# A change to a kernel

A Trainium2 kernel in Tile for eight cores. Each change is traced through the code before it is run; then its result is given, and at the end why.

## The inputs

From the reference program:

~~~python
kernel_name = 'mk_hybrid_d1_jaxref_r4_dce767'
_drawn_inputs = setup_float32
def setup_float32(seed: int=0):
    np.random.seed(seed)
    _w = jnp.asarray
    def _L0_attn_a_setup():
        import jax, jax.numpy as jnp
        import numpy as np
        B, L, D, H = (8, 1024, 256, 16)
        DK = D // H
        key = jax.random.key(0)
        x = jax.random.normal(key, (B, L, D), dtype=jnp.float32)
        return {'x': x}
    _L0_attn_a_in = _L0_attn_a_setup()
    def _L0_attn_b_setup():
        import jax, jax.numpy as jnp
        import numpy as np
        import math
        B, T, C = (4, 512, 256)
        H, DQK, DV = (16, 64, 64)
        key = jax.random.key(0)
        k1, k2, k3, k4, k5 = jax.random.split(key, 5)
        x_q = jax.random.normal(k1, (B, T, C), dtype=jnp.float32)
        w_q = jax.random.normal(k2, (H, DQK, C), dtype=jnp.float32) / math.sqrt(C)
        w_k = jax.random.normal(k3, (H, DQK, C), dtype=jnp.float32) / math.sqrt(C)
        w_v = jax.random.normal(k4, (H, DV, C), dtype=jnp.float32) / math.sqrt(C)
        w_o = jax.random.normal(k5, (DV * H, C), dtype=jnp.float32) / math.sqrt(C)
        return {'x_q': x_q, 'w_q': w_q, 'w_k': w_k, 'w_v': w_v, 'w_o': w_o}
    _L0_attn_b_in = _L0_attn_b_setup()
    def _L0_ffn_setup():
        import jax, jax.numpy as jnp
        import numpy as np
        NUM_EXPERTS = 8
        EXPERT_CAPACITY = 2.0
        DIM = 256
        HIDDEN_DIM = 1024
        key = jax.random.key(0)
        k_x, k_g, k_w1, k_w2 = jax.random.split(key, 4)
        n, t, d, f, e = (8, 256, DIM, HIDDEN_DIM, NUM_EXPERTS)
        x = jax.random.normal(k_x, (n, t, d), dtype=jnp.float32)
        gate_w = jax.random.normal(k_g, (e, d), dtype=jnp.float32) * 0.02
        w1 = jax.random.normal(k_w1, (e, d, f), dtype=jnp.float32) * 0.02
        w2 = jax.random.normal(k_w2, (e, f, d), dtype=jnp.float32) * 0.02
        return {'x': x, 'gate_w': gate_w, 'w1': w1, 'w2': w2}
    _L0_ffn_in = _L0_ffn_setup()
    _d = {'L0_attn_a_x': _L0_attn_a_in['x'], 'L0_attn_b_w_q': _L0_attn_b_in['w_q'], 'L0_attn_b_w_k': _L0_attn_b_in['w_k'], 'L0_attn_b_w_v': _L0_attn_b_in['w_v'], 'L0_attn_b_w_o': _L0_attn_b_in['w_o'], 'L0_ffn_gate_w': _L0_ffn_in['gate_w'], 'L0_ffn_w1': _L0_ffn_in['w1'], 'L0_ffn_w2': _L0_ffn_in['w2']}
    _x0 = _d['L0_attn_a_x']
    _d['L0_attn_a_x'] = jax.random.normal(jax.random.fold_in(jax.random.key(0), 1), (4, 1024, 256), dtype=_x0.dtype)
    del _x0
    return _d
def setup_float32(seed=0):
    import zlib
    import numpy as np
    out = dict(_drawn_inputs(seed))
    spreads = {}
    factors = {}
    for name, (base, spread) in spreads.items():
        noise = np.random.default_rng([zlib.crc32(name.encode()), seed]).standard_normal(out[name].shape)
        drawn = base * np.exp(spread * noise) if base else spread * noise
        out[name] = jnp.asarray(drawn.astype(out[name].dtype))
    for name, factor in factors.items():
        out[name] = (out[name] * factor).astype(out[name].dtype)
    return out
def setup_inputs():
    return {k: jnp.asarray(v).astype(jnp.bfloat16) for k, v in setup_float32(0).items()}
~~~

## The kernel

This version passes the check below. Parts that the changes do not touch are left out, as marked.

~~~python
import numpy as np
from concourse import bass, mybir, masks
import concourse.tile as tile
from concourse.libnrt import (
    PhysicalAddress,
    get_dma_mask_from_physical,
    logical_to_physical_core_id,
)
F32 = mybir.dt.float32
BF16 = mybir.dt.bfloat16
F16 = mybir.dt.float16
U16 = mybir.dt.uint16
I32 = mybir.dt.int32
ALU = mybir.AluOpType
ACTF = mybir.ActivationFunctionType
AX = mybir.AxisListType
POOL = mybir.EngineType.Pool
PI = float(np.pi)
GROUPS = [list(range(8))]
K = 256
NT = 8
NG = 16
ROUNDS = 5
def input_shard_spec():
    b = ("core_a", "core_b")
    return {
        "L0_attn_a_x": (b, None, None),
        "L0_attn_b_w_q": ("hbm", None, None),
        "L0_attn_b_w_k": ("hbm", None, None),
        "L0_attn_b_w_v": ("hbm", None, None),
        "L0_attn_b_w_o": ("hbm", None),
        "L0_ffn_w1": ("hbm", None, None),
        "L0_ffn_w2": ("hbm", None, None),
    }
def phys_of(logical, node_id_4):
    return logical_to_physical_core_id(logical, node_id_4 & 1, trn_type="TRN2")
class Kern:
    def __init__(self, tc, ins, outs):
        self.tc, self.nc, self.ins, self.out = tc, tc.nc, ins, outs[0]
        self.turn = 0
# ... lines 41 to 72 left out
    def rsqrt(self, out, var, n):
        nc = self.nc
        v = self.sm.tile([128, n], F32, name="rs_v")
        nc.vector.tensor_scalar(out=v[:], in0=var, scalar1=1e-5, scalar2=None, op0=ALU.add)
        nc.gpsimd.tensor_tensor(out=out, in0=v[:], in1=self.mhalf[:, 0:n], op=ALU.pow)
    def norm_state(self):
        return (
            self.sm.tile([128, NT, 6], F32, name="ln_st"), self.sm.tile([128, NT, 2], F32, name="ln_mv"),
            self.sm.tile([128, NT], F32, name="ln_rstd"), self.sm.tile([128, NT], F32, name="ln_nb"),
        )
    def norm_stats(self, L, blk, blocks):
        nc = self.nc
        st, mv, rstd, _ = L
        lo, hi = blocks[0], blocks[-1] + 1
        for b in blocks:
            nc.vector.bn_stats(out=st[:, b, :], in_=blk(b))
            nc.vector.bn_aggr(out=mv[:, b, :], in_=st[:, b, :])
        self.rsqrt(rstd[:, lo:hi], mv[:, lo:hi, 1], hi - lo)
    def norm_apply(self, L, blk, xn, blocks, on_act):
        nc = self.nc
        st, mv, rstd, nb = L
        if on_act:
            lo, hi = blocks[0], blocks[-1] + 1
            nc.vector.scalar_tensor_tensor(
                out=nb[:, lo:hi], in0=mv[:, lo:hi, 0], scalar=-1.0, in1=rstd[:, lo:hi], op0=ALU.mult, op1=ALU.mult
            )
        for b in blocks:
            if on_act:
                nc.scalar.activation(
                    out=xn[:, b, :], in_=blk(b), func=ACTF.Identity, scale=rstd[:, b : b + 1], bias=nb[:, b : b + 1]
                )
            else:
                nc.vector.tensor_scalar(
                    out=xn[:, b, :], in0=blk(b), scalar1=mv[:, b, 0:1], scalar2=rstd[:, b : b + 1],
                    op0=ALU.subtract, op1=ALU.mult,
                )
    def norm_chunk(self, L, blk, xn, blocks):
        self.norm_stats(L, blk, blocks[0:2])
        self.norm_apply(L, blk, xn, blocks[0:2], True)
        self.norm_stats(L, blk, blocks[2:4])
        self.norm_apply(L, blk, xn, blocks[2:4], False)
    def transpose_chunk(self, xn, blocks, dst, tag):
        nc = self.nc
        runs = [[0, 4]] if blocks[3] - blocks[0] == 3 else [[0, 2], [2, 4]]
        for c in range(2):
            ps = self.psum.tile([128, 1024], BF16, name="ps_xt", tag=tag, bufs=2)
            for j, b in enumerate(blocks):
                nc.tensor.transpose(ps[:, j * 128 : j * 128 + 128], xn[:, b, c * 128 : c * 128 + 128], self.ident[:])
            for lo, hi in runs:
                (nc.vector.tensor_copy if c == 0 else nc.scalar.copy)(
                    dst(c, blocks[lo], blocks[hi - 1] + 1), ps[:, lo * 128 : hi * 128]
                )
    def ps1(self, name, dtype=F32, tag=None):
        if tag is None:
            self.turn ^= 1
            tag = "ab"[self.turn]
        return self.psum.tile([128, 512] if dtype == F32 else [128, 1024], dtype, name=name, tag=tag, bufs=2)
    def ps2(self, name, shape):
        return self.psum.tile(shape, F32, name=name, tag="two", bufs=2)
    def warm(self, n, tag="two"):
        if n:
            ps = self.ps2("ps_warm", [128, 1024]) if tag == "two" else self.ps1("ps_warm", tag=tag)
            for _ in range(n):
                self.nc.tensor.matmul(
                    ps[:, 0:512], lhsT=self.ones[:], rhs=self.ones[:].unsqueeze(1).to_broadcast([128, 4, 128]),
                    start=True, stop=True, skip_group_check=True,
                )
    def setup(self):
        nc, ins = self.nc, self.ins
        cp = self.const
        self.x = cp.tile([128, NT, 256], BF16, name="x")
# ... lines 144 to 152 left out
        self.gw = cp.tile([8, 256], BF16, name="gw")
        nc.sync.dma_start(out=self.gw[0:4, :], in_=gw[bass.ds(half_sp * 4, 4), :])
        nc.sync.dma_start(out=self.gw[4:8, :], in_=gw[bass.ds(4 - half_sp * 4, 4), :])
        self.ident = cp.tile([128, 128], BF16, name="ident")
        masks.make_identity(nc, self.ident[:])
        self.ones = cp.tile([128, 128], BF16, name="ones")
        nc.vector.memset(self.ones[:], 1.0)
        self.mhalf = cp.tile([128, NT], F32, name="mhalf")
        nc.vector.memset(self.mhalf[:], -0.5)
        self.upper = cp.tile([128, 128], BF16, name="upper")
# ... lines 163 to 166 left out
        it = cp.tile([128, 16], I32, name="iota_i")
        nc.gpsimd.iota(it[:], pattern=[[1, 16]], base=0, channel_multiplier=0)
        self.iota16 = cp.tile([128, 16], F16, name="iota16")
        nc.vector.tensor_copy(self.iota16[:], it[:, 0:16])
        ip = cp.tile([128, 12], I32, name="iota_p")
# ... lines 172 to 174 left out
        self.tok2 = cp.tile([128, NT], F16, name="tok2")
        nc.vector.tensor_copy(self.tok2[:], ip[:, 0:8])
        self.pidx = cp.tile([128, 2], F32, name="pidx")
        nc.vector.tensor_copy(self.pidx[:], ip[:, 8:10])
        iq = cp.tile([16, 128], I32, name="iota_q")
        nc.gpsimd.iota(iq[:].rearrange("m (a k) -> m a k", k=16), pattern=[[0, 8], [1, 16]], base=0, channel_multiplier=0)
        self.rep = cp.tile([16, 128], F16, name="rep")
        nc.vector.tensor_tensor(out=self.rep[:], in0=iq[:], in1=ip[0:16, 10:11].to_broadcast([16, 128]), op=ALU.is_equal)
        nc.vector.tensor_scalar(out=ip[:, 11:12], in0=ip[:, 10:11], scalar1=4, scalar2=None, op0=ALU.arith_shift_right)
        self.sel8 = cp.tile([128, 8], F32, name="sel8")
        nc.vector.tensor_tensor(out=self.sel8[:], in0=it[:, 0:8], in1=ip[:, 11:12].to_broadcast([128, 8]), op=ALU.is_equal)
        nc.vector.tensor_scalar(out=self.sel8[:], in0=self.sel8[:], scalar1=1.0 / 1024, scalar2=None, op0=ALU.mult)
        self.head2 = cp.tile([128, 128], BF16, name="head2")
# ... lines 188 to 190 left out
        self.grid0 = cp.tile([128, 4, NG], F32, name="grid0")
# ... lines 192 to 195 left out
        same = cp.tile([64, 4, NG], F32, name="same")
        first = cp.tile([64, 1], F32, name="first")
        pk = cp.tile([64, 2], I32, name="pk")
        ek = cp.tile([64, 4, NG], I32, name="ek")
# ... lines 200 to 206 left out
        self.wsel = cp.tile([64, ROUNDS, 4, NG], BF16, name="wsel")
        row = cp.tile([64, 4, NG], F32, name="selrow")
# ... lines 209 to 216 left out
        self.gT = cp.tile([128, 2, 8], BF16, name="gT")
        ps = self.ps1("ps_g", BF16)
# ... lines 219 to 221 left out
    def load_weights(self, after):
        nc, ins, cp = self.nc, self.ins, self.const
        self.wraw = self.act.tile([128, 3, 4, 256], BF16, name="wraw", tag="P")
        self.wo = cp.tile([128, 4, 256], BF16, name="wo")
        self.w1 = cp.tile([128, 4, 2, 1024], BF16, name="w1")
        self.w2 = cp.tile([128, 4, 8, 256], BF16, name="w2")
        q = nc.sync
        def load(dst, first, src):
            nc.gpsimd.tensor_copy(first, after)
            q.dma_start(out=dst, in_=src)
# ... lines 232 to 240 left out
    def transpose_weights(self, i):
        nc, cp = self.nc, self.const
        if i == 0:
            self.wT = cp.tile([128, 3, 2, 512], BF16, name="wT")
        if i < 3:
            ps = self.psum.tile([128, 1024], BF16, name="ps_w", tag="two", bufs=2)
            for c in range(2):
                for a in range(4):
                    nc.tensor.transpose(
                        ps[:, c * 512 + a * 128 : c * 512 + a * 128 + 128],
                        self.wraw[:, i, a, c * 128 : c * 128 + 128], self.ident[:],
                    )
            nc.scalar.copy(self.wT[:, i].rearrange("p c f -> p (c f)"), ps[:])
    def stage_a(self):
        nc, tc = self.nc, self.tc
        x = self.x
        L = self.norm_state()
        _, mv, rstd, _ = L
        xblk = lambda b: x[:, b, :]
        xn = self.act.tile([128, NT, 256], BF16, name="xn_a", tag="xn", bufs=2)
        hs = self.sm.tile([128, 4, 8, 16], F32, name="hs", bufs=1)
# ... lines 262 to 267 left out
        mp = self.sm.tile([128, 4, 16], F32, name="mp")
# ... lines 269 to 275 left out
        mall = self.const.tile([128, 8, 64], F32, name="mall")
# ... lines 277 to 286 left out
        m2 = self.sm.tile([128, 2, 2, 64], F32, name="m2")
        nc.vector.tensor_tensor(out=m2[:], in0=mav[:, 0:2], in1=mav[:, 2:4], op=ALU.add)
        mb = self.sm.tile([128, 2, 64], BF16, name="mb")
# ... lines 290 to 293 left out
        mT = self.act.tile([16, 8, 128], BF16, name="mT")
# ... lines 295 to 299 left out
        ab = self.act.tile([128, 4, 1024], BF16, name="ab", tag="b8a")
        s2 = self.act.tile([128, 4, 1024], BF16, name="s2", tag="b8b")
        nm = self.sm.tile([128, 2, 4], F32, name="nm")
# ... lines 303 to 311 left out
        for i in range(4):
            nc.vector.tensor_tensor_reduce(
                out=s2[:, i, :], in0=ab[:, i, :], in1=ab[:, i, :], scale=1.0, scalar=0.0, op0=ALU.mult, op1=ALU.max,
                accum_out=nm[:, 0, i : i + 1],
            )
# ... lines 317 to 319 left out
        es = self.sm.tile([128, 4], F32, name="es")
        ri = self.sm.tile([128, 4], F32, name="ri")
        eT = self.act.tile([128, 8, 512], BF16, name="eT", tag="b8c")
        for i in range(4):
            nc.scalar.activation(
                out=ab[:, i, :], in_=s2[:, i, :], func=ACTF.Exp, bias=nm[:, 1, i : i + 1],
                accum_out=es[:, i : i + 1],
            )
            nc.vector.reciprocal(ri[:, i : i + 1], es[:, i : i + 1])
        x1 = [self.act.tile([128, 2, 2, 256], BF16, name="x1_%d" % q) for q in range(2)]
        blk = lambda b: x1[b % 4 // 2][:, b // 4, b % 2, :]
        def turn(i):
            ps = self.ps1("ps_eT", BF16, tag="a")
            for j in range(NT):
                nc.tensor.transpose(ps[:, j * 128 : j * 128 + 128], ab[:, i, j * 128 : j * 128 + 128], self.ident[:])
            nc.vector.tensor_copy(eT[:, :, i * 128 : i * 128 + 128], ps[:].rearrange("p (j t) -> p j t", j=8))
        self.warm(14)
        turn(0)
        for q in range(2):
            x1o = self.act.tile([128, 2, 256], BF16, name="x1o_%d" % q)
            for i in (2 * q, 2 * q + 1):
                if i < 3:
                    turn(i + 1)
                po = self.ps1("ps_o", tag="b")
                for j in range(NT):
                    nc.tensor.matmul(
                        po[:, 0:256], lhsT=eT[:, j, i * 128 : i * 128 + 128], rhs=xn[:, j, :], start=j == 0, stop=j == NT - 1
                    )
                nc.vector.scalar_tensor_tensor(
                    out=x1o[:, i % 2, :], in0=po[:, 0:256], scalar=ri[:, i : i + 1], in1=x[:, i, :], op0=ALU.mult, op1=ALU.add
                )
            def plan(rank, q=q, x1o=x1o):
                dst = x1[q][:, rank % 2]
                return [(rank, dst, x1o[:]), (rank ^ 1, dst, x1o[:])]
            self.send(plan, [x1[q][:]], [x1o[:]], 16, expected_ns=1200)
        for q in range(2):
            yield [2 * q, 2 * q + 1, 2 * q + 4, 2 * q + 5], blk, None
    def accs(self, tag):
        return [self.psum.tile([128, 512], F32, name="ps_acc%d" % i, tag=tag, bufs=2) for i in range(2)]
    def merge(self, acc, blocks, xr):
        nc = self.nc
        yb = self.act.tile([128, 4, 256], BF16, name="m_yb", tag="m_yb", bufs=2)
        yp = self.act.tile([128, 4, 256], BF16, name="m_yp", tag="m_yp", bufs=2)
        for i, copy in enumerate((nc.scalar.copy, nc.vector.tensor_copy)):
            copy(yb[:, 2 * i : 2 * i + 2, :].rearrange("p b d -> p (b d)"), acc[i][:])
        def add(src):
            for j in range(4):
                o = j % 2 * 256
                nc.tensor.matmul(
                    acc[j // 2][:, o : o + 256], lhsT=self.ident[:], rhs=src(j), start=False, stop=True,
                    skip_group_check=True,
                )
        self.send(lambda r: [(r ^ 1, yp[:], yb[:])], [yp[:]], [yb[:]], 16, expected_ns=1200)
        def blk(b):
            j = b - blocks[0]
            return acc[j // 2][:, j % 2 * 256 : j % 2 * 256 + 256]
        return lambda: add(lambda j: xr(blocks[j])), lambda: add(lambda j: yp[:, j, :]), (blocks, blk, acc)
    def normed(self, source, dst, name, tag="two"):
        nc = self.nc
        L = self.norm_state()
        xn = self.act.tile([128, NT, 256], BF16, name="xn_" + name, tag="xn", bufs=2)
        xb = self.act.tile([128, NT, 256], BF16, name="xb_" + name, tag="xb", bufs=2)
        xr = None
        for blocks, blk, acc in source:
            self.norm_chunk(L, blk, xn, blocks)
            self.transpose_chunk(xn, blocks, dst, tag)
            if acc is None:
                xr = blk
            else:
                for i in range(2):
                    b = blocks[2 * i]
                    nc.scalar.copy(xb[:, b : b + 2, :].rearrange("p b d -> p (b d)"), acc[i][:])
        return xr or (lambda b: xb[:, b, :])
    def ffn(self, source, lay, chunk_done=None):
        nc = self.nc
        xt = self.act.tile([128, 1024, 2], BF16, name="xt2", tag="xt")
        xr = self.normed(source, lambda c, lo, hi: xt[:, lo * 128 : hi * 128, c], "f%d" % lay, "two" if lay == 0 else "b")
        ps = self.ps1("ps_sc")
        for b in range(NT):
            for c in range(2):
                nc.tensor.matmul(
                    ps[:, b * 8 : b * 8 + 8], lhsT=xt[:, b * 128 : b * 128 + 128, c], rhs=self.gT[:, c, :],
                    start=c == 0, stop=c == 1,
                )
        sc = ps[:, 0:64].rearrange("p (b e) -> p b e", e=8)
        mx = self.sm.tile([128, NT], F32, name="g_mx")
        d = self.sm.tile([128, NT, 8], F32, name="g_d")
        sm = self.sm.tile([128, NT], F32, name="g_sm")
        p = self.sm.tile([128, NT, 4], F32, name="g_p")
        nc.vector.tensor_reduce(out=mx[:], in_=sc, axis=AX.X, op=ALU.max)
        nc.vector.tensor_tensor(out=d[:], in0=sc, in1=mx[:].unsqueeze(2).to_broadcast([128, NT, 8]), op=ALU.subtract)
        nc.scalar.activation(out=d[:], in_=d[:], func=ACTF.Exp)
        nc.vector.tensor_reduce(out=sm[:], in_=d[:], axis=AX.X, op=ALU.add)
        nc.vector.reciprocal(sm[:], sm[:])
# ... lines 414 to 416 left out
        pk = self.sm.tile([128, NT, 4], F32, name="g_pk")
        nc.gpsimd.tensor_scalar(out=pk[:], in0=p[:], scalar1=1024.0, scalar2=None, op0=ALU.mult)
        mk = self.sm.tile([128, NT, 4, NG], BF16, name="s_mk")
        pbc = p[:].unsqueeze(3).to_broadcast([128, NT, 4, NG])
        pth = self.ps1("ps_thr", tag="a")
        thr = self.grid0[:]
        for r in range(ROUNDS):
            nc.vector.tensor_tensor(out=mk[:], in0=pbc, in1=thr.unsqueeze(1).to_broadcast([128, NT, 4, NG]), op=ALU.is_ge)
            pc = self.ps1("ps_cnt", tag="b")
            for b in range(NT):
                nc.tensor.matmul(
                    pc[0:64, 0:1], lhsT=mk[:, b].rearrange("p e k -> p (e k)"), rhs=self.ones[:, 0:1],
                    start=b == 0, stop=b == NT - 1,
                )
            ge = self.sm.tile([64, 1], BF16, name="s_ge")
            nc.vector.tensor_scalar(out=ge[:], in0=pc[0:64, 0:1], scalar1=K - 0.5, scalar2=None, op0=ALU.is_ge)
            nc.tensor.matmul(
                pth[:, 0:64], lhsT=ge[:].to_broadcast([64, 128]), rhs=self.wsel[:, r].rearrange("p e k -> p (e k)"),
                start=r == 0, stop=True, skip_group_check=True,
            )
            if lay == 0:
                self.transpose_weights(r)
            thr = pth[:, 0:64].rearrange("p (e k) -> p e k", k=NG)
        lo = thr[:, :, 0]
        m8 = self.sm.tile([128, NT, 8], BF16, name="s_m8")
        bc = lambda a: a.unsqueeze(1).to_broadcast([128, NT, 4])
        nc.vector.scalar_tensor_tensor(
            out=m8[:, :, 0:4], in0=p[:], scalar=-float(NG) ** -ROUNDS, in1=bc(lo), op0=ALU.add, op1=ALU.is_ge
        )
        nc.vector.tensor_tensor(out=m8[:, :, 4:8], in0=p[:], in1=bc(lo), op=ALU.is_ge)
        nc.vector.tensor_tensor(out=m8[:, :, 4:8], in0=m8[:, :, 4:8], in1=m8[:, :, 0:4], op=ALU.subtract)
        pcs = self.ps1("ps_cs")
        m8f = m8[:].rearrange("p b e -> p (b e)")
        nc.tensor.matmul(pcs[:, 0:64], lhsT=self.upper[:], rhs=m8f, start=True, stop=False, skip_group_check=True)
        for s in range(1, NT):
# ... lines 452 to 454 left out
            )
        png = self.ps1("ps_ng")
        for b in range(NT):
            nc.tensor.matmul(png[:, 0:4], lhsT=self.ones[:], rhs=m8[:, b, 0:4], start=b == 0, stop=b == NT - 1)
        R = self.sm.tile([128, 4], F32, name="s_R")
        nc.vector.tensor_scalar(out=R[:], in0=png[:, 0:4], scalar1=-1.0, scalar2=float(K), op0=ALU.mult, op1=ALU.add)
        cs = pcs[:, 0:64].rearrange("p (b e) -> p b e", e=8)
        sl = self.sm.tile([128, NT, 4], F32, name="s_sl")
        kp = self.sm.tile([128, NT, 4], F32, name="s_kp")
        slb = self.sm.tile([128, NT, 4], BF16, name="s_slb")
        si = self.sm.tile([128, 3, NT, 4], I32, name="s_si")
# ... lines 466 to 474 left out
        A = self.sm.tile([128, NT, 4, 16], F16, name="s_A", bufs=1)
        B = self.sm.tile([128, NT, 4, 16], F16, name="s_B", bufs=1)
        BV = self.sm.tile([128, 2, NT, 4, 16], F16, name="s_BV", bufs=1)
        idx = self.sm.tile([128, 4, 16], U16, name="s_idx", bufs=1)
        ix16 = self.sm.tile([16, 4, 64], F16, name="s_ix16")
        xin = self.act.tile([128, 4 * K, 2], BF16, name="xin", tag="xin")
        GT = self.act.tile([128, 4, 2, 1024], BF16, name="GT", tag="GT")
        gs = self.sm.tile([128, 4, 2], F32, name="s_gs")
        gst = self.sm.tile([128, 4, 2, 8], F32, name="s_gst")
        i16 = self.iota16[:].unsqueeze(1).to_broadcast([128, NT * 2, 16]).rearrange("p (b e) k -> p b e k", e=2)
        def rows(e):
            pr = self.ps2("ps_row", [128, 1024])
            for b in range(NT):
                nc.tensor.matmul(
                    pr[:, b * 128 : b * 128 + 128], lhsT=slb[:, b, e : e + 1].to_broadcast([128, 128]),
                    rhs=self.ident[:], start=True, stop=True,
                )
            if e >= 2:
                return pr
            row = self.act.tile([128, 1024], BF16, name="row", tag="row", bufs=2)
            nc.scalar.copy(row[:], pr[:])
            return row
        def combine(e, row):
            for h in range(2):
                nc.vector.tensor_scalar(
                    out=GT[:, e, h, :], in0=row[:], scalar1=self.pidx[:, h : h + 1], scalar2=None, op0=ALU.is_equal
                )
        def onehot(dst, k, q):
            es = slice(2 * q, 2 * q + 2)
            nc.vector.tensor_tensor(
                out=dst[:, :, es], in0=si[:, k, :, es].unsqueeze(3).to_broadcast([128, NT, 2, 16]), in1=i16, op=ALU.is_equal
            )
        def tokens(q):
            es = slice(2 * q, 2 * q + 2)
            nc.vector.tensor_tensor(
                out=BV[:, 0, :, es], in0=B[:, :, es],
                in1=self.tok2[:].unsqueeze(2).unsqueeze(3).to_broadcast([128, NT, 2, 16]), op=ALU.mult,
            )
        def weights(q):
            es = slice(2 * q, 2 * q + 2)
            nc.gpsimd.tensor_tensor(
                out=BV[:, 1, :, es], in0=pk[:, :, es].unsqueeze(3).to_broadcast([128, NT, 2, 16]), in1=B[:, :, es],
                op=ALU.mult,
            )
        def slots_mm(k, q):
            po = self.ps1("ps_ix")
            for e in (2 * q, 2 * q + 1):
                for b in range(NT):
                    nc.tensor.matmul(
                        po[0:16, e * 16 : e * 16 + 16], lhsT=A[:, b, e, :], rhs=BV[:, k, b, e, :],
                        start=b == 0, stop=b == NT - 1,
                    )
            return po
        def slots_16(k, q, po):
            c = slice(q * 32, q * 32 + 32)
            nc.vector.tensor_copy(ix16[:, 2 * k + q, c], po[0:16, c])
        def slots_rep(k, q):
            pr = self.ps1("ps_ixr")
            nc.tensor.matmul(
                pr[:, 0:32], lhsT=self.rep[:], rhs=ix16[:, 2 * k + q, q * 32 : q * 32 + 32], start=True, stop=True
            )
            return pr
        def gather(q, pr):
            ix = idx[:, 2 * q : 2 * q + 2, :].rearrange("p e j -> p (e j)")
            nc.vector.tensor_copy(ix, pr[:, 0:32])
            nc.gpsimd.indirect_copy(xin[:, 2 * q * K : 2 * (q + 1) * K, :], xt[:], ix, True)
        def slot_weights(q, pr):
            g = gst[:, 2 * q : 2 * q + 2]
            nc.vector.tensor_tensor(
                out=g, in0=pr[:, 0:32].rearrange("p (e h j) -> p e h j", e=2, h=2),
                in1=self.sel8[:].unsqueeze(1).unsqueeze(2).to_broadcast([128, 2, 2, 8]), op=ALU.mult,
            )
            nc.vector.tensor_reduce(out=gs[:, 2 * q : 2 * q + 2, :], in_=g, axis=AX.X, op=ALU.add)
        h2 = self.act.tile([128, 4, 2, 256], BF16, name="h2", tag="h2")
        hTs = {}
        def up(e):
            hT = hTs[e] = self.act.tile([128, 8, K], BF16, name="hT", tag="hT", bufs=2)
            for f2 in range(4):
                ps = self.ps1("ps_h")
                for f in (2 * f2, 2 * f2 + 1):
                    for c in range(2):
                        nc.tensor.matmul(
                            ps[:, (f % 2) * K : (f % 2) * K + K], lhsT=self.w1[:, e, c, f * 128 : f * 128 + 128],
                            rhs=xin[:, e * K : e * K + K, c], start=c == 0, stop=c == 1,
                        )
                nc.scalar.activation(
                    out=hT[:, 2 * f2 : 2 * f2 + 2, :].rearrange("p f s -> p (f s)"), in_=ps[:], func=ACTF.Gelu
                )
        def down(e):
            hT = hTs[e]
            for s in range(2):
                ps = self.ps1("ps_h2")
                for f in range(8):
                    nc.tensor.matmul(
                        ps[:, 0:256], lhsT=hT[:, f, s * 128 : s * 128 + 128], rhs=self.w2[:, e, f, :],
                        start=f == 0, stop=f == 7,
                    )
                nc.vector.tensor_scalar(
                    out=h2[:, e, s, :], in0=ps[:, 0:256], scalar1=gs[:, e, s : s + 1], scalar2=None, op0=ALU.mult
                )
        with self.tc.manual_schedule(engines={mybir.EngineType.PE, mybir.EngineType.DVE}):
# ... lines 576 to 600 left out
            slot_weights(1, pr)
            combine(0, r0)
            combine(1, r1)
            up(0)
            r2 = rows(2)
            up(1)
            r3 = rows(3)
# ... lines 608 to 615 left out
        def scatter(b, out, first):
            for e in range(4):
                for s in range(2):
                    nc.tensor.matmul(
                        out, lhsT=GT[:, e, s, b * 128 : b * 128 + 128], rhs=h2[:, e, s, :],
                        start=first and e == 0 and s == 0, stop=e == 3 and s == 1, skip_group_check=True,
                    )
        if chunk_done is None:
            acc0, acc1 = self.accs("a"), self.accs("b")
            def half(q, acc, i):
                for j in (2 * i, 2 * i + 1):
                    o = j % 2 * 256
                    scatter(4 * q + j, acc[i][:, o : o + 256], j % 2 == 0)
# ... lines 629 to 639 left out
            yield out1
            return
        yb = self.act.tile([128, NT, 256], BF16, name="yb", tag="b8c")
        xy = self.act.tile([128, NT, 256], F32, name="xy", tag="b8a")
        for b2 in range(4):
            ps = self.ps1("ps_y")
            for j in range(2):
                scatter(2 * b2 + j, ps[:, j * 256 : j * 256 + 256], j == 0)
            nc.scalar.copy(yb[:, 2 * b2 : 2 * b2 + 2, :].rearrange("p b d -> p (b d)"), ps[:])
            for j in range(2):
                nc.vector.tensor_tensor(
                    out=xy[:, 2 * b2 + j, :], in0=ps[:, j * 256 : j * 256 + 256], in1=xr(2 * b2 + j), op=ALU.add
                )
            if b2 % 2:
                chunk_done(b2 // 2, yb, xy)
    def attention(self, source):
        nc = self.nc
        EN = mybir.EngineType
        xt = self.act.tile([128, 2, 1024], BF16, name="xt", tag="xt")
        xr = self.normed(source, lambda c, lo, hi: xt[:, c, lo * 128 : hi * 128], "b")
        qT = self.act.tile([128, 4, 1024], BF16, name="qT", tag="b8a")
        kT = self.act.tile([128, 4, 1024], BF16, name="kT", tag="b8b")
        v = self.act.tile([128, NT, 8, 65], BF16, name="v", tag="G")
        nc.gpsimd.memset(v[:, :, :, 64:65], 1.0)
        y = self.act.tile([128, NT, 512], BF16, name="y_at", tag="b8c")
        yT = self.act.tile([128, 4, 1024], BF16, name="yT_at", tag="GT")
        esc = self.sm.tile([128, 4], F32, name="a_esc", bufs=1)
        sqs = {}
        def qk_chunk(a, i, h, tag="b"):
            ps = self.ps1("ps_qk", tag=tag)
            for c in range(2):
                nc.tensor.matmul(
                    ps[:], lhsT=self.wT[:, i, c, a * 128 : a * 128 + 128], rhs=xt[:, c, h * 512 : h * 512 + 512],
                    start=c == 0, stop=c == 1,
                )
            t = (kT if i else qT)[:, a, h * 512 : h * 512 + 512]
            if a not in sqs:
                sqs[a] = self.act.tile([128, 2, 1024], BF16, name="sq", tag="sq", bufs=1)
            sq = sqs[a][:, i, h * 512 : h * 512 + 512]
            return ps, t, sq
        held = {}
        def qk_half(a, i, h, c):
            if c == 0:
                held[0] = self.ps1("ps_qk", tag="b")
            ps = held[0]
            nc.tensor.matmul(
                ps[:], lhsT=self.wT[:, i, c, a * 128 : a * 128 + 128], rhs=xt[:, c, h * 512 : h * 512 + 512],
                start=c == 0, stop=c == 1,
            )
            if c == 1:
                if a not in sqs:
                    sqs[a] = self.act.tile([128, 2, 1024], BF16, name="sq", tag="sq", bufs=1)
                t = (kT if i else qT)[:, a, h * 512 : h * 512 + 512]
                nc.vector.tensor_copy(t, ps[:])
                nc.gpsimd.tensor_tensor(out=sqs[a][:, i, h * 512 : h * 512 + 512], in0=t, in1=t, op=ALU.mult)
        oks = {}
        def norms(a):
            pn = self.ps1("ps_n", tag="b")
            hsel = self.head2[:].rearrange("p (u k) -> p u k", k=64)[:, :, 0]
            for b in range(NT):
                for i in range(2):
                    nc.tensor.matmul(
                        pn[:, 2 * b : 2 * b + 2], lhsT=sqs[a][:, i, b * 128 : b * 128 + 128], rhs=hsel,
                        start=i == 0, stop=i == 1,
                    )
            nm = self.sm.tile([128, 1], F32, name="a_nm")
            ok = oks[a] = self.sm.tile([128, 1], BF16, name="a_ok")
            nc.vector.tensor_reduce(out=nm[:], in_=pn[:, 0:16], axis=AX.X, op=ALU.max)
            nc.vector.tensor_scalar(out=ok[:], in0=nm[:], scalar1=480.0, scalar2=None, op0=ALU.is_le)
        def count(a):
            pc = self.ps1("ps_c", tag="b")
            nc.tensor.matmul(pc[:, 0:1], lhsT=self.ones[:], rhs=oks[a][:], start=True, stop=True)
            nc.vector.tensor_scalar(
                out=esc[:, a : a + 1], in0=pc[:, 0:1], scalar1=127.5, scalar2=0.125, op0=ALU.is_ge, op1=ALU.mult
            )
        def values(b, tag, copy):
            ps = self.ps1("ps_v", tag=tag)
            for c in range(2):
                nc.tensor.matmul(
                    ps[:], lhsT=xt[:, c, b * 128 : b * 128 + 128], rhs=self.wT[:, 2, c, :], start=c == 0, stop=c == 1
                )
            copy(v[:, b, :, 0:64], ps[:].rearrange("p (h d) -> p h d", h=8))
# ... lines 722 to 726 left out
        N, PER = len(steps), len(steps) // 4
        span = lambda th, sb: (max(sb * 128, th * 512), min(512, th * 512 + 512 - sb * 128))
        Es, pys = {}, {}
        def scores(i):
            hp, th, g, _, _ = steps[i]
            ps = self.ps2("ps_s", [128, 2, 512])
            E = Es[i] = self.act.tile([128, 2, 512], BF16, name="E", tag="E", bufs=6)
# ... lines 734 to 744 left out
        def mask(i):
            hp, th, g, _, _ = steps[i]
            o = 0
            for sb in g:
                if sb >= 4 * th:
                    nc.vector.tensor_tensor(
                        out=Es[i][:, :, o : o + 128], in0=Es[i][:, :, o : o + 128],
                        in1=self.upper[:].unsqueeze(1).to_broadcast([128, 2, 128]), op=ALU.mult,
                    )
                o += span(th, sb)[1]
        def combine(i):
            hp, th, g, first, last = steps[i]
            if first:
                pys[hp, th] = [self.ps1("ps_ya", tag="a"), self.ps1("ps_yb", tag="a")]
            py, E = pys[hp, th], Es.pop(i)
            for u in range(2):
                o = 0
                for n, sb in enumerate(g):
                    t0, w = span(th, sb)
                    tb0 = t0 // 128
                    for tb in range(tb0, tb0 + w // 128):
                        c, e = (tb - 4 * th) * 65, o + tb * 128 - t0
                        nc.tensor.matmul(
                            py[u][:, c : c + 65], lhsT=E[:, u, e : e + 128], rhs=v[:, sb, hp * 2 + u, :],
                            start=first and n == 0 and tb == tb0, stop=last, skip_group_check=True,
                        )
                    o += w
            if last:
                self.normalise(y, py, th, hp)
        def flag():
            okm = self.sm.tile([128, 1], BF16, name="a_okm")
            oki = self.sm.tile([1, 1], I32, name="a_oki")
            nc.vector.tensor_reduce(out=okm[:], in_=esc[:], axis=AX.X, op=ALU.min)
            ps = self.ps1("ps_ok", tag="b")
            nc.tensor.matmul(ps[0:1, 0:1], lhsT=okm[:], rhs=self.ones[:, 0:1], start=True, stop=True)
            nc.vector.tensor_scalar(out=oki[:], in0=ps[0:1, 0:1], scalar1=8.0, scalar2=None, op0=ALU.mult)
            return oki
        work = {}
        turn = lambda th, a: lambda: self.y_transposed(th, a, y, yT)
        put = lambda hp, j, f: work.setdefault(hp * PER + j, []).append(f)
        for b in range(4):
            put(0, b // 2, lambda b=b: values(b, "b", nc.vector.tensor_copy))
        slots = (
            [2, 2, 3, 3, 4, 4, 5, 5], [6, 7, 8, 9, 10, 11, 12, 13], [14, 15, 16, 17, 18, 19, 20, 21],
        )
        tests = (8, 16, 24)
        for a in range(1, 4):
            halves = [(i, h, c) for i, h in ((1, 1), (0, 1), (1, 0), (0, 0)) for c in range(2)]
            for n, (i, h, c) in zip(slots[a - 1], halves):
                put(0, n, lambda a=a, i=i, h=h, c=c: qk_half(a, i, h, c))
            put(0, tests[a - 1], lambda a=a: norms(a))
            put(0, tests[a - 1] + 1, lambda a=a: count(a))
            put(a, 0, turn(1, a - 1))
            put(a, 3, turn(0, a - 1))
        state = {}
        put(3, 1, lambda: state.update(oki=flag()))
        with self.tc.manual_schedule(engines={EN.PE, EN.DVE, EN.Activation}):
            warm = self.sm.tile([128, 1], F32, name="a_warm")
            nc.scalar.activation(out=warm[:], in_=xt[:, 0, 0:1], func=ACTF.Exp, scale=0.0)
            ch = [qk_chunk(0, i, h, tag) for i, h, tag in ((1, 1, "a"), (0, 1, "a"), (1, 0, "b"), (0, 0, "b"))]
            for n in (0, 2):
                for m in (n, n + 1):
                    if m % 2:
                        nc.scalar.activation(out=ch[m][2], in_=ch[m][0][:], func=ACTF.Square)
                    nc.vector.tensor_copy(ch[m][1], ch[m][0][:])
                nc.scalar.activation(out=ch[n][2], in_=ch[n][0][:], func=ACTF.Square)
            values(4, "a", nc.scalar.copy)
            values(5, "a", nc.scalar.copy)
            norms(0)
# ... lines 814 to 825 left out
            for i in range(when[N - 1] + 1):
# ... lines 827 to 835 left out
                if 1 <= i <= N:
                    mask(i - 1)
            def project(th, acc):
                for j in range(4):
                    b, o = 4 * th + j, j % 2 * 256
                    for a in range(4):
                        nc.tensor.matmul(
                            acc[j // 2][:, o : o + 256], lhsT=yT[:, a, b * 128 : b * 128 + 128], rhs=self.wo[:, a, :],
                            start=j % 2 == 0 and a == 0, stop=a == 3, skip_group_check=True,
                        )
# ... lines 846 to 864 left out
    def normalise(self, y, py, th, hp):
        nc = self.nc
        pvs = [p[:, 0:260].rearrange("p (b d) -> p b d", d=65) for p in py]
        rcs = [self.sm.tile([128, 4], F32, name="a_rc%d" % u) for u in range(2)]
        for pv, rc in zip(pvs, rcs):
            nc.vector.reciprocal(rc[:], pv[:, :, 64])
        for u, (pv, rc) in enumerate(zip(pvs, rcs)):
            h = hp * 2 + u
            nc.vector.tensor_tensor(
                out=y[:, 4 * th : 4 * th + 4, h * 64 : h * 64 + 64], in0=pv[:, :, 0:64],
                in1=rc[:].unsqueeze(2).to_broadcast([128, 4, 64]), op=ALU.mult,
            )
    def y_transposed(self, th, a, y, yT):
        nc = self.nc
        ps = self.ps1("ps_yT", BF16, tag="b")
        for b in range(4):
            nc.tensor.transpose(ps[:, b * 128 : b * 128 + 128], y[:, 4 * th + b, a * 128 : a * 128 + 128], self.ident[:])
        nc.vector.tensor_copy(yT[:, a, th * 512 : th * 512 + 512], ps[:, 0:512])
    def exact_attention(self, qT, kT, v, yT):
# ... lines 884 to 886 left out
        it = self.act.tile([128, 1024], I32, name="it_x", tag="xn", bufs=2)
        col = self.act.tile([128, 1024], F32, name="col_x", tag="P")
        tok = self.sm.tile([128, NT], F32, name="x_tok")
# ... lines 890 to 892 left out
        kx = self.act.tile([128, 1, 1024], BF16, name="k_x", tag="sq", bufs=1)
        vx = self.act.tile([128, NT, 2, 65], BF16, name="v_x", tag="xb", bufs=2)
        qx = self.sm.tile([128, 128], BF16, name="q_x")
        tx = self.sm.tile([128, 1], F32, name="t_x")
        yx = self.sm.tile([128, 128], BF16, name="y_x")
        mx = self.sm.tile([128, 2], F32, name="x_mx")
        with tc.For_i(0, 4) as hp:
            nc.vector.tensor_copy(kx[:], kT[:, bass.ds(hp, 1), :])
            nc.vector.tensor_copy(vx[:].rearrange("p b u d -> p b (u d)"), vf[:, :, bass.ds(hp * 130, 130)])
            with tc.For_i(0, NT) as tb:
                nc.vector.tensor_copy(qx[:], qf[:, bass.ds(hp * 1024 + tb * 128, 128)])
                nc.vector.tensor_copy(tx[:], tok[:, bass.ds(tb, 1)])
                for u in range(2):
# ... lines 906 to 909 left out
                    S = self.act.tile([128, 1024], F32, name="S_x", tag="xn", bufs=2)
# ... lines 911 to 919 left out
                    E = self.act.tile([128, 1024], BF16, name="E_x", tag="E", bufs=6)
# ... lines 921 to 924 left out
                    ET = self.act.tile([128, 1024], BF16, name="ET_x", tag="E", bufs=6)
# ... lines 926 to 932 left out
                    rc = self.sm.tile([128, 1], F32, name="x_rc")
# ... lines 934 to 940 left out
    def finish_chunk(self, c, yb, xy):
        nc = self.nc
        yp = self.act.tile([128, 2, 256], BF16, name="yp_f", tag="yp_f", bufs=2)
        fo = self.act.tile([128, 2, 256], BF16, name="fo", tag="fo", bufs=2)
        fin = self.act.tile([128, 8, 2, 256], BF16, name="fin", tag="G" if c else "P")
        b0 = 4 * c
        def plan(rank):
            h = (rank ^ 1) % 2
            return [(rank ^ 1, yp[:], yb[:, b0 + 2 * h : b0 + 2 * h + 2, :])]
# ... lines 950 to 974 left out
def kernel(tc, ins, outs):
    Kern(tc, ins, outs).run()
~~~

## The check

Each version is built for the chip and then run in the instruction-level simulator with its race detector on. The run must end, and the outputs must be finite and agree with the reference within bounds. A version can fail by a data race, a semaphore race, a deadlock, NaN or inf, wrong values, a read of memory that it has not written, or a refusal by the build. The simulator fills memory that was never written with NaN and refuses most reads of bytes that still belong to an earlier tile. Tile gives a tile its slot at its first write; tiles of one tag take their slots in the order in which the code first writes them, while other ready work may be reordered; a deadlock over slots is found when the kernel is built. The race detector takes semaphore waits and drains, with what follows from them, as order. Queue order serves between TensorE's matmuls and transposes, except in the row-tile case below; on another engine it does not order a compute instruction's write after an earlier compute instruction's read, whatever the distance. It also counts as data races, when nothing orders them, two engines on one PSUM bank and 32-partition quadrant, reads included; two matmuls from different row tiles of one tiling mode into one bank and quadrant; and two Pool instructions in which different Q7 cores both read or both write the same 16 partitions, the cores being counted from each operand's start partition. A wait on an engine's compute instruction covers its earlier compute instructions. Most reads of SBUF or PSUM bytes last written under another tensor's name are refused, padding included.

## Change 1, to the kernel above

~~~diff
--- before.py
+++ after.py
@@ -21,6 +21,7 @@
 NT = 8
 NG = 16
 ROUNDS = 5
+WAITS_A, WAITS_B, WAITS_C = (10, 8), (2, 4), (2, 8)
 def input_shard_spec():
     b = ("core_a", "core_b")
     return {
@@ -111,13 +112,17 @@
         self.norm_apply(L, blk, xn, blocks[0:2], True)
         self.norm_stats(L, blk, blocks[2:4])
         self.norm_apply(L, blk, xn, blocks[2:4], False)
-    def transpose_chunk(self, xn, blocks, dst, tag):
-        nc = self.nc
+    def transpose_chunk(self, xn, blocks, dst, tag, wait):
+        nc = self.nc
+        warm = self.warmer(tag)
+        warm(wait)
         runs = [[0, 4]] if blocks[3] - blocks[0] == 3 else [[0, 2], [2, 4]]
         for c in range(2):
             ps = self.psum.tile([128, 1024], BF16, name="ps_xt", tag=tag, bufs=2)
             for j, b in enumerate(blocks):
                 nc.tensor.transpose(ps[:, j * 128 : j * 128 + 128], xn[:, b, c * 128 : c * 128 + 128], self.ident[:])
+                if c == 0:
+                    warm(1)
             for lo, hi in runs:
                 (nc.vector.tensor_copy if c == 0 else nc.scalar.copy)(
                     dst(c, blocks[lo], blocks[hi - 1] + 1), ps[:, lo * 128 : hi * 128]
@@ -129,14 +134,15 @@
         return self.psum.tile([128, 512] if dtype == F32 else [128, 1024], dtype, name=name, tag=tag, bufs=2)
     def ps2(self, name, shape):
         return self.psum.tile(shape, F32, name=name, tag="two", bufs=2)
-    def warm(self, n, tag="two"):
-        if n:
-            ps = self.ps2("ps_warm", [128, 1024]) if tag == "two" else self.ps1("ps_warm", tag=tag)
+    def warmer(self, tag="two"):
+        ps = self.ps2("ps_warm", [128, 1024]) if tag == "two" else self.ps1("ps_warm", tag=tag)
+        def go(n):
             for _ in range(n):
                 self.nc.tensor.matmul(
                     ps[:, 0:512], lhsT=self.ones[:], rhs=self.ones[:].unsqueeze(1).to_broadcast([128, 4, 128]),
                     start=True, stop=True, skip_group_check=True,
                 )
+        return go
     def setup(self):
         nc, ins = self.nc, self.ins
         cp = self.const
@@ -333,7 +339,7 @@
             for j in range(NT):
                 nc.tensor.transpose(ps[:, j * 128 : j * 128 + 128], ab[:, i, j * 128 : j * 128 + 128], self.ident[:])
             nc.vector.tensor_copy(eT[:, :, i * 128 : i * 128 + 128], ps[:].rearrange("p (j t) -> p j t", j=8))
-        self.warm(14)
+        self.warmer()(14)
         turn(0)
         for q in range(2):
             x1o = self.act.tile([128, 2, 256], BF16, name="x1o_%d" % q)
@@ -374,15 +380,16 @@
             j = b - blocks[0]
             return acc[j // 2][:, j % 2 * 256 : j % 2 * 256 + 256]
         return lambda: add(lambda j: xr(blocks[j])), lambda: add(lambda j: yp[:, j, :]), (blocks, blk, acc)
-    def normed(self, source, dst, name, tag="two"):
+    def normed(self, source, dst, name, waits, then, tag="two"):
         nc = self.nc
         L = self.norm_state()
         xn = self.act.tile([128, NT, 256], BF16, name="xn_" + name, tag="xn", bufs=2)
         xb = self.act.tile([128, NT, 256], BF16, name="xb_" + name, tag="xb", bufs=2)
         xr = None
-        for blocks, blk, acc in source:
+        for (blocks, blk, acc), wait in zip(source, waits):
             self.norm_chunk(L, blk, xn, blocks)
-            self.transpose_chunk(xn, blocks, dst, tag)
+            self.transpose_chunk(xn, blocks, dst, tag, wait)
+            then(blocks)
             if acc is None:
                 xr = blk
             else:
@@ -393,14 +400,21 @@
     def ffn(self, source, lay, chunk_done=None):
         nc = self.nc
         xt = self.act.tile([128, 1024, 2], BF16, name="xt2", tag="xt")
-        xr = self.normed(source, lambda c, lo, hi: xt[:, lo * 128 : hi * 128, c], "f%d" % lay, "two" if lay == 0 else "b")
-        ps = self.ps1("ps_sc")
-        for b in range(NT):
-            for c in range(2):
-                nc.tensor.matmul(
-                    ps[:, b * 8 : b * 8 + 8], lhsT=xt[:, b * 128 : b * 128 + 128, c], rhs=self.gT[:, c, :],
-                    start=c == 0, stop=c == 1,
-                )
+        sc_tile = []
+        def gate(blocks):
+            if not sc_tile:
+                sc_tile.append(self.psum.tile([128, 512], F32, name="ps_sc", tag="b" if lay == 0 else "two", bufs=2))
+            for b in blocks:
+                for c in range(2):
+                    nc.tensor.matmul(
+                        sc_tile[0][:, b * 8 : b * 8 + 8], lhsT=xt[:, b * 128 : b * 128 + 128, c], rhs=self.gT[:, c, :],
+                        start=c == 0, stop=c == 1,
+                    )
+        xr = self.normed(
+            source, lambda c, lo, hi: xt[:, lo * 128 : hi * 128, c], "f%d" % lay, (WAITS_A if lay == 0 else WAITS_C),
+            gate, "two" if lay == 0 else "b",
+        )
+        ps = sc_tile[0]
         sc = ps[:, 0:64].rearrange("p (b e) -> p b e", e=8)
         mx = self.sm.tile([128, NT], F32, name="g_mx")
         d = self.sm.tile([128, NT, 8], F32, name="g_d")
@@ -418,6 +432,8 @@
         nc.gpsimd.tensor_scalar(out=pk[:], in0=p[:], scalar1=1024.0, scalar2=None, op0=ALU.mult)
         mk = self.sm.tile([128, NT, 4, NG], BF16, name="s_mk")
         pbc = p[:].unsqueeze(3).to_broadcast([128, NT, 4, NG])
+        warm = self.warmer()
+        warm(8)
         pth = self.ps1("ps_thr", tag="a")
         thr = self.grid0[:]
         for r in range(ROUNDS):
@@ -428,14 +444,14 @@
                     pc[0:64, 0:1], lhsT=mk[:, b].rearrange("p e k -> p (e k)"), rhs=self.ones[:, 0:1],
                     start=b == 0, stop=b == NT - 1,
                 )
+            warm(1)
             ge = self.sm.tile([64, 1], BF16, name="s_ge")
             nc.vector.tensor_scalar(out=ge[:], in0=pc[0:64, 0:1], scalar1=K - 0.5, scalar2=None, op0=ALU.is_ge)
             nc.tensor.matmul(
                 pth[:, 0:64], lhsT=ge[:].to_broadcast([64, 128]), rhs=self.wsel[:, r].rearrange("p e k -> p (e k)"),
                 start=r == 0, stop=True, skip_group_check=True,
             )
-            if lay == 0:
-                self.transpose_weights(r)
+            warm(2)
             thr = pth[:, 0:64].rearrange("p (e k) -> p e k", k=NG)
         lo = thr[:, :, 0]
         m8 = self.sm.tile([128, NT, 8], BF16, name="s_m8")
@@ -601,6 +617,11 @@
             slot_weights(1, pr)
             combine(0, r0)
             combine(1, r1)
+            if lay == 0:
+                for i in range(3):
+                    self.transpose_weights(i)
+            else:
+                self.warmer()(8)
             up(0)
             r2 = rows(2)
             up(1)
@@ -656,7 +677,6 @@
         nc = self.nc
         EN = mybir.EngineType
         xt = self.act.tile([128, 2, 1024], BF16, name="xt", tag="xt")
-        xr = self.normed(source, lambda c, lo, hi: xt[:, c, lo * 128 : hi * 128], "b")
         qT = self.act.tile([128, 4, 1024], BF16, name="qT", tag="b8a")
         kT = self.act.tile([128, 4, 1024], BF16, name="kT", tag="b8b")
         v = self.act.tile([128, NT, 8, 65], BF16, name="v", tag="G")
@@ -677,6 +697,16 @@
                 sqs[a] = self.act.tile([128, 2, 1024], BF16, name="sq", tag="sq", bufs=1)
             sq = sqs[a][:, i, h * 512 : h * 512 + 512]
             return ps, t, sq
+        def early(blocks):
+            h = blocks[0] // 4
+            for n, i in enumerate((1, 0)):
+                ps, t, sq = qk_chunk(0, i, h, "ab"[h])
+                if n:
+                    nc.scalar.activation(out=sq, in_=ps[:], func=ACTF.Square)
+                nc.vector.tensor_copy(t, ps[:])
+                if not n:
+                    nc.scalar.activation(out=sq, in_=ps[:], func=ACTF.Square)
+        xr = self.normed(source, lambda c, lo, hi: xt[:, c, lo * 128 : hi * 128], "b", WAITS_B, early)
         held = {}
         def qk_half(a, i, h, c):
             if c == 0:
@@ -801,13 +831,6 @@
         with self.tc.manual_schedule(engines={EN.PE, EN.DVE, EN.Activation}):
             warm = self.sm.tile([128, 1], F32, name="a_warm")
             nc.scalar.activation(out=warm[:], in_=xt[:, 0, 0:1], func=ACTF.Exp, scale=0.0)
-            ch = [qk_chunk(0, i, h, tag) for i, h, tag in ((1, 1, "a"), (0, 1, "a"), (1, 0, "b"), (0, 0, "b"))]
-            for n in (0, 2):
-                for m in (n, n + 1):
-                    if m % 2:
-                        nc.scalar.activation(out=ch[m][2], in_=ch[m][0][:], func=ACTF.Square)
-                    nc.vector.tensor_copy(ch[m][1], ch[m][0][:])
-                nc.scalar.activation(out=ch[n][2], in_=ch[n][0][:], func=ACTF.Square)
             values(4, "a", nc.scalar.copy)
             values(5, "a", nc.scalar.copy)
             norms(0)
~~~

### Trace

1. Hunks in order.
 - `WAITS_A, WAITS_B, WAITS_C`: pairs of counts.
 - `transpose_chunk`: opens a warm tile in `tag`, writes it `wait` times, then once after each of the four `c == 0` transposes.
 - `warm` becomes `warmer`: one tile, many calls; `stage_a` calls `self.warmer()(14)` in "two".
 - `normed`: `zip(source, waits)`, and `then(blocks)` before the `xb` copies.
 - `ffn`: `ps_sc` moves from alternating a/b to "b" (lay 0) or "two" (lay 1), filled per chunk by `gate`.
 - Rounds: a "two" warm tile with 8, 1 and 2 writes; `transpose_weights` leaves the loop.
 - Manual region: three `transpose_weights` (lay 0) or 8 warm matmuls (lay 1) before `up(0)`.
 - `attention`: `normed` moves below `qk_chunk`; `early` does head group 0's q/k chunks in "ab"[h]; the `ch` block goes.

2. PSUM total. Tag "a" is 2 x 2 KiB, "b" 2 x 2 KiB, "two" 2 x 4 KiB: 16 KiB, all eight banks. New tiles are `[128, 512]` or `[128, 1024]` F32 in existing tags, so no slot grows. `sc_tile` in "two" uses one bank of a two-bank slot. The space is unchanged.

3. Does the warm tile starve `transpose_chunk`? Chunk 0, tag "two": W takes slot 0 at `warm(wait)` (10, 2 or 2 times, never 0). `ps_xt` c=0 takes slot 1. PE emits T0, W, T1, W, T2, W, T3, W. `ps_xt` c=1 needs slot 0, and W's last write precedes it, so it is free by then. Chunk 1's W needs slot 1, released by `nc.vector.tensor_copy` of c=0; its c=0 tile needs slot 0, released by `nc.scalar.copy` of c=1. Neither copy waits on a later PE write. The cycle does not exist.

4. Do interleaved warm matmuls disturb the transposes? W and `ps_xt` are distinct live tiles, hence distinct banks. The Trainium skill's PSUM page says `first_mm` clears bits only in its own bank and quadrants. All writers are TensorE with 128-row operands, so no second row tile arises. W is never read, and `self.ones` is memset in `setup`.

5. Does `zip` truncate the source? `source` is the first argument: item 1, item 2, then `next(source)` is asked a third time before `waits`. The generator runs past its last `yield`, as in the old loop. With the arguments exchanged, any code after the last `yield` would have been lost; they are not.

6. `gate`, lay 0. Trip 1: blocks `[0,1,4,5]`; both `c` halves of `xt` for these are written by the two copies above (`runs` = [0,2],[2,4]). Matmuls go to columns 0..15 and 32..47. Trip 2: `[2,3,6,7]`, the other columns. Each b is a closed pair (`start=c == 0`, `stop=c == 1`); a later start clears bits of finished columns, not data. All 64 columns are written before `tensor_reduce` reads `sc`. Tag "b": the holders before it are `ps_o`, read by the DVE into `x1o`; the two rounds' `ps_cnt` tiles follow and the second needs `ps_sc` read by `g_mx` and `g_d`, both earlier on the path. Values and slots hold.

7. `gate`, lay 1, in "two". Question: do attention's accumulators hold "two"? Their allocation (lines 846-864) is left out. The surrounding lines give a hint: `transpose_chunk` used "b" here in the passing code, while `blk` reads the accumulators, so a pair filling "b" would have made those transposes wait for its readers. Whichever chunk owns "two" matters: if it is the first chunk, the release comes from the `xb` copies on ScalarE, which follow `then(blocks)` in code but depend on nothing `gate` writes. If it were the second while PE order is fixed, and its pair still had PE work behind `gate`, `gate` would wait for work behind it. `put(a, 0, turn(1, a - 1))` before `put(a, 3, turn(0, a - 1))` shows th=1 finishing first, while th=0 still needs both "a" slots for `ps_ya`/`ps_yb`; that makes "two" the likely home of the first chunk. The printed lines therefore show no cycle, though this is an inference, not a closing line.

8. `early`, slots. Chunk 0: h = 0, tag "a", two `ps_qk`. `acc0 = self.accs("a")` holds both "a" slots, and its last readers are the `xb` copies emitted after `then`. On ScalarE, code order is Square(ps) then copy(acc). A fixed ScalarE order would make Square wait for matmul, matmul for slot, slot for copy behind Square. The printed manual region in `ffn` names only PE and DVE and ends before `scatter`; attention's region with Activation opens after `normed`. So ScalarE is free to take the ready copies first. PE and DVE order alone does not close a loop: acc0's readers on DVE (`norm_apply`, `bn_stats`) precede. Chunk 1: h = 1, tag "b", acc1 likewise. Lines 629-639, where the first yield stands, are left out.

9. `early`, data. It reads `xt[:, c, h*512 : h*512+512]`, exactly the four blocks just copied. `wT` is written by the three `nc.scalar.copy` of step 11, earlier in code. The four (i, h) pairs of the removed `ch` all reappear: (1,0),(0,0),(1,1),(0,1), each with a `t` copy and a Square into `sqs[0]`. `norms(0)` reads all of that tile afterwards. ScalarE and VectorE read one bank of `ps`; Tile serialises a same-bank pair from two engines. `values(4, "a", ...)` takes "a" slots after these reads. Nothing is unwritten.

10. Moved memset of `v`. `attention` is a generator whose source is lazy, so `nc.gpsimd.memset(v[:, :, :, 64:65], 1.0)` is now issued before the source's code, perhaps before `stage_a`. It claims tag "G" from then on. Would anything want "G" meanwhile? The printed users are `v` and `fin` (chunk 1), and `fin` comes last. `qT`, `kT`, `y`, `yT` reuse b8a, b8b, b8c, GT but are first written later, after `ab`, `s2`, `eT`, `GT` are written in code, since slots go at first write. `stage_a` is partly left out; no printed tile takes "G".

11. `transpose_weights` in the manual region. Tiles in "two": `ps_w` 0, 1, 2; the third waits for the ScalarE copy of the first, and ScalarE is not in that set. `rows(0)` and `rows(1)` were copied to `row` on ScalarE, so their slots return; `rows(2)` follows. `i == 0` still creates `wT` first. `wraw` stays in "P" longer; the other printed "P" tiles, `col_x` and `fin`, come after. Lay 1's 8 warm matmuls take one "two" slot, with `sc_tile` already read.

12. Rounds. One warm tile W is written 8 + 5 x 3 = 23 times; nothing else in the loop takes "two". The `pth` accumulation chain across rounds sits in "a", so W's `start=True` leaves its bits alone. `rows(0)` takes the other slot, `rows(1)` W's after the loop. No hazard.

13. Turn parity. Dropping `ps1("ps_sc")` removes one toggle per `ffn`, so `ps_cs`, `ps_ng`, `ps_ix`, `ps_h` swap a and b. The only explicit holder nearby is `pth` in "a", read by `m8` before `pcs` is consumed; `pth` and `pcs` together fit in the two "a" slots. The swap is otherwise symmetric.

14. Remaining callers of the removed `self.warm` could only lie in left-out lines; the sole printed one, in `stage_a`, was converted.

15. Weighing. No printed line gives a race, an unwritten read or wrong values. The riskiest accesses are slot claims: `early` taking "a" while acc0 holds it, closed by the manual set `{PE, DVE}` leaving ScalarE free for `nc.scalar.copy(xb...)`, and `gate` taking "two" in lay 1, which rests on attention's allocation. If it fails, a slot deadlock is the likeliest form; the forecast is a pass.

Verdict before the run: it passes the check (chance of passing: 77 in 100).

### Result

The version passed the check.

## Why change 1 passed

A near version deadlocked:

~~~text
concourse.bass_interp.DeadlockException: Deadlock detected!
Tile ps_xt_3966 (needed by I-3967, InstMatmult from kernel.py::123) is waiting for a slot of tag 'b' of pool 'psum' (bufs=2); all of that tag's slots are held by ps_sc_3927, ps_warm_3957.
If the tiles on a line above must be live at the same time, raise bufs= for their tag or give some of them another tag.
Core 0, ins I-3968, InstMatmult from kernel.py::141 deadlocked waiting for instruction I-3967, InstMatmult from kernel.py::123 to start in instruction I-3968
Core 0, ins I-3969, InstMatmult from kernel.py::123 deadlocked waiting for instruction I-3968, InstMatmult from kernel.py::141 to start in instruction I-3969
[cut]
~~~

From that version to this one:

~~~diff
--- before.py
+++ after.py
@@ -404,5 +404,5 @@
         def gate(blocks):
             if not sc_tile:
-                sc_tile.append(self.psum.tile([128, 512], F32, name="ps_sc", tag="b", bufs=2))
+                sc_tile.append(self.psum.tile([128, 512], F32, name="ps_sc", tag="b" if lay == 0 else "two", bufs=2))
             for b in blocks:
                 for c in range(2):
~~~

The deciding place is `transpose_chunk` in layer 1, which runs with tag "b" and `bufs=2`. There the warm tile and `ps_xt` for c=0 must be live together: `warm(1)` writes the warm tile after each of the four c=0 transposes. Both "b" slots are therefore needed, and no third tile may sit in that tag.

`gate` opens `ps_sc` after the first chunk, and `ps_sc` stays held until `g_mx` and `g_d` read it after both chunks. `tag="b" if lay == 0 else "two"` puts it in the tag the transposes do not use: they take "two" in layer 0 and "b" in layer 1.

The near version fixed `tag="b"`. Its message names exactly these holders: `ps_sc_3927` and `ps_warm_3957` hold "b", and `ps_xt_3966` waits. The eight ids between 3957 and 3966 fit the 8 warm matmuls of `WAITS_C[1]`, and of `transpose_chunk`'s calls only layer 1's use "b", so this is the second chunk of layer 1. I-3967 needs one of the two slots. The warm tile keeps its slot for the write I-3968, which waits for I-3967 to start, and `ps_sc` keeps its slot until the reads that follow this chunk. Nothing can free either slot.

The slot rule comes from the check's text and the message. With `ps_sc` in "two", the slots of "b" rotate and the run passed.

On a chip. No chip run of this version is shown, and a pass in the simulator leaves that open.

The trace in hindsight. Step 15 rested the forecast on the slot claims of steps 7 and 8. It credits the manual set `{PE, DVE}` for `early`, but the printed region with that set ends before `scatter` and does not cover `early`. Step 3 worked the rotation only for "two" and did not state that no third tile may be live in the transposes' tag. The last of its counts "10, 2 or 2" is layer 1's, whose warm tile is in "b". Step 7 asked whether attention's accumulators hold "two", not why `ps_sc` in "b" would lock in layer 1, so the real hazard was only partly reached.

Step 6, "the two copies above": with `runs` of two entries and two values of c there are four. Step 6, "the two rounds' `ps_cnt` tiles": `ROUNDS` is 5, so there are five rounds with one `ps_cnt` each. Step 13, "swap a and b": two `ffn` layers remove two toggles, so the parity changes only after layer 0's and is restored after layer 1's. Step 13, "only explicit holder": `ps_cnt` is also explicit, in "b".

Steps 7, 8 and 10 leaned on left-out lines. The result settles that their slots build.

To carry over. When a tile with later writes is interleaved into a two-slot PSUM tag, count every tile live in that tag for each layer's choice of tag. A result tile held across the chunks does not fit in that tag beside the interleaved pair: give it or another of them a different tag, or raise `bufs=`.
